# A change to a kernel

A Trainium2 kernel in raw Bass. Each change is traced through the code before it is run; then its result is given, and at the end why.

## The kernel

This version passes the check below. Parts that the changes do not touch are left out, as marked.

~~~python
from contextlib import ExitStack, contextmanager
import concourse.bass as bass
from concourse import mybir
ALU = mybir.AluOpType
ACT = mybir.ActivationFunctionType
AX = mybir.AxisListType.X
F32 = mybir.dt.float32
F32R = mybir.dt.float32r
I32 = mybir.dt.int32
U32 = mybir.dt.uint32
ds = bass.ds
P = 128
EPS = 1e-5
TOP = 2
DMA = 16
PAIR = 2
WQ = 4
class Steps:
    def __init__(self, eng, sem):
        self.eng, self.sem, self.n, self.base = eng, sem, 0, 0
    def mark(self, ins):
        ins.then_inc(self.sem, 1)
        self.n += 1
    def wait(self, apart=None):
        if apart:
            apart(self.eng, self.sem, self.base + self.n)
        else:
            self.eng.wait_ge(self.sem, self.base + self.n)
    @contextmanager
    def loop(self, trips, per):
        before = self.n
        with self.eng.Fori(0, trips) as i:
            self.base = i * per
            yield i
        assert self.n - before == per, f"{self.n - before} steps in the body, not {per}"
        self.base, self.n = 0, before + trips * per
def build_program(nc, x, ctx, Wq, bq, Wk, bk, router_w, gate_w, up_w, down_w, in_w, conv_w, conv_b,
                  xp_w, dtp_w, dtp_b, A_log, D_skip, gate2_w, w1, b1, w2, b2, out):
    B, L, DM = x.shape
    C = ctx.shape[2]
    CK = C // P
    T = L // P
    NT = B * T
    K = DM // P
    E, _, F = gate_w.shape
    FH = F // 2
    NS = A_log.shape[1]
    DI = in_w.shape[0]
    DC = DI // P
    R = dtp_w.shape[1]
    TAPS = conv_w.shape[2]
    XD = R + 2 * NS
    E2, _, FF = w1.shape
    FT = FF // P
    SLOT_TILES = B * L * TOP // P + E
    SLOTS = SLOT_TILES * P
    NP = NS // PAIR
    UB = DC * NP
    assert UB == 2 * NS
    assert DI == DM == L and SLOT_TILES == (B - 1) * NS and F == 2 * FH and TAPS == 4 and E == NS
    def dram(name, shape):
        return nc.dram_tensor(name, shape, F32, kind="Internal").ap()
# ... lines 63 to 69 left out
    top = ExitStack()
    with top:
        def sem(name):
            return top.enter_context(nc.semaphore(name))
        def sb(stack, name, shape, dt=F32):
            return stack.enter_context(nc.sbuf_tensor(name, shape, dt))
        DA = [top.enter_context(nc.psum_tensor(f"decay{i}", [P, PAIR, L], F32)) for i in range(2)]
        PS = [DA[i // 2][:, i % 2, :] for i in range(4)]
        PS += [top.enter_context(nc.psum_tensor(f"bank{i}", [P, 512], F32))[:] for i in range(4, 8)]
        YS, TURN, UP, DOWN = PS[4:8]
# ... lines 80 to 94 left out
        DT = sb(a, "DT", [P, B, DC, L])
        DTU = sb(a, "DTU", [P, B, DC, L])
        U = sb(a, "U", [P, DC, L])
# ... lines 98 to 104 left out
        SC = sb(a, "SC", [P, NT, E])
# ... lines 106 to 111 left out
        XP = sb(s, "XP", [P, DC, L + TAPS - 1])
        XH = sb(s, "XH", [P, DC, L])
        ZZ = sb(s, "ZZ", [P, DC, L])
        ND = sb(s, "ND", [P, DC, L])
        RL = sb(s, "RL", [P, DC, L])
# ... lines 117 to 132 left out
        QKT = sb(q, "QKT", [P, 2, L])
        XNT = sb(q, "XNT", [P, K, L])
        ATT = sb(q, "ATT", [P, K, L])
        PR = sb(q, "PR", [P, T, L])
        X1A = sb(q, "X1A", [P, T, DM])
        XN1 = sb(q, "XN1", [P, T, DM])
        XN = sb(q, "XN", [P, T, DM])
        XB = sb(q, "XB", [P, T, DM])
# ... lines 141 to 147 left out
        S = [sb(m, f"S{j}", [P, PAIR, L]) for j in range(NP)]
        Bb = [sb(m, f"Bb{j}", [P, PAIR, L]) for j in range(NP)]
        Cb = [sb(m, f"Cb{j}", [P, PAIR, L]) for j in range(NP)]
        r = ExitStack()
        tri = sb(r, "tri", [P, P])
        M8 = sb(r, "M8", [P, NT, 8])
        I8 = sb(r, "I8", [P, NT, 8], U32)
        IF = sb(r, "IF", [P, TOP, NT])
        OH = sb(r, "OH", [P, TOP, NT, E])
        MM = sb(r, "MM", [P, NT, E])
        PX = sb(r, "PX", [P, NT + 1, E])
        PO = sb(r, "PO", [P, NT, E])
        PSEL = sb(r, "PSEL", [P, TOP, NT, E])
        posf = sb(r, "posf", [P, TOP, NT])
        cnt = sb(r, "cnt", [P, E])
        cnti = sb(r, "cnti", [P, E], I32)
        tiles = sb(r, "tiles", [P, E])
        incl = sb(r, "incl", [P, E])
        off = sb(r, "off", [P, E])
        iota_j = sb(r, "iota_j", [P, SLOT_TILES])
        texf = sb(r, "texf", [P, SLOT_TILES])
        tokid = sb(r, "tokid", [P, NT])
        diff = sb(r, "diff", [P, NT])
        ex = sb(r, "ex", [P, NT])
        den = sb(r, "den", [P, NT])
        iota_r = sb(r, "iota_r", [P, P])
        jq = sb(r, "jq", [P, TOP, NT])
        jqi = sb(r, "jqi", [P, TOP, NT], I32)
        jf = sb(r, "jf", [P, TOP, NT])
        rf = sb(r, "rf", [P, TOP, NT])
        row_hot = sb(r, "row_hot", [P, TOP * NT, P])
        tile_hot = sb(r, "tile_hot", [P, TOP, NT, SLOT_TILES])
        cmpj = tile_hot[:, 0].rearrange("p t j -> p (t j)").rearrange("p (j e) -> p j e", e=E)
        r.close()
        f = ExitStack()
        WGU = [sb(f, f"WGU{i}", [P, 2, K, F]) for i in range(2)]
        WD = [sb(f, f"WD{i}", [FH, 2, DM]) for i in range(2)]
        XG = [sb(f, f"XG{i}", [P, DM]) for i in range(2)]
        XGT = [sb(f, f"XGT{i}", [P, K, P]) for i in range(2)]
        gcol = [sb(f, f"gcol{i}", [P, 1], I32) for i in range(2)]
        TG = [sb(f, f"TG{i}", [P, F]) for i in range(2)]
        HH = [sb(f, f"HH{i}", [P, F]) for i in range(2)]
        HT = [sb(f, f"HT{i}", [FH, 2, P]) for i in range(2)]
        YT = sb(f, "YT", [P, DM])
        f.close()
        m.close()
        g = ExitStack()
        X1 = sb(g, "X1", [P, T, DM])
        X2 = sb(g, "X2", [P, T, DM])
        X3 = sb(g, "X3", [P, T, DM])
        Y1 = sb(g, "Y1", [P, T, DM])
        Y2 = sb(g, "Y2", [P, T, DM])
        ZN = sb(g, "ZN", [P, T, DM])
        ZT = sb(g, "ZT", [P, T, DM])
        ZN3 = sb(g, "ZN3", [P, T, DM])
        XT3 = sb(g, "XT3", [P, K, L])
        norm3 = (sb(g, "stats3", [P, T, 6]), sb(g, "mv3", [P, T, 2]), sb(g, "vare3", [P, T]), sb(g, "rstd3", [P, T]))
        tsum = sb(g, "tsum", [P, E2])
        lsum = sb(g, "lsum", [P, E2])
        lmax = sb(g, "lmax", [P, 8])
        lidf = sb(g, "lidf", [P, TOP])
        lsel = sb(g, "lsel", [P, TOP, NT])
        loh = sb(g, "loh", [P, TOP, E2])
        ltmp = sb(g, "ltmp", [P, TOP, NT, E2])
        lme = sb(g, "lme", [P, NT])
        lden = sb(g, "lden", [P, NT])
        g.close()
        a.close()
        h = ExitStack()
        W1R = sb(h, "W1R", [P, TOP, K, FF])
        W2R = sb(h, "W2R", [P, TOP, FT, DM])
        W1H = [sb(h, f"W1H{i}", [P, K, P], F32R) for i in range(2)]
        W1L = [sb(h, f"W1L{i}", [P, K, P], F32R) for i in range(2)]
        W2H = [sb(h, f"W2H{i}", [P, DM], F32R) for i in range(2)]
        W2L = [sb(h, f"W2L{i}", [P, DM], F32R) for i in range(2)]
        HF = [sb(h, f"HF{i}", [P, L]) for i in range(2)]
        HFH = [sb(h, f"HFH{i}", [P, L], F32R) for i in range(2)]
        HFL = [sb(h, f"HFL{i}", [P, L], F32R) for i in range(2)]
        O = sb(h, "O", [P, T, DM])
# ... lines 227 to 229 left out
        XS = sb(h, "XS", [P, K // 2, L])
        XSH = [sb(h, f"XSH{i}", [P, K, L], F32R) for i in range(2)]
        XSL = [sb(h, f"XSL{i}", [P, K, L], F32R) for i in range(2)]
# ... lines 233 to 284 left out
        slots_ready = sem("slots_ready")
        bb_loaded = [sem(f"bb_loaded{j}") for j in range(NP)]
        cb_loaded = [sem(f"cb_loaded{j}") for j in range(NP)]
        ul_loaded = sem("ul_loaded")
        da_ready = sem("da_ready")
        dbu_ready = sem("dbu_ready")
        scan_done = sem("scan_done")
        hc_ready = sem("hc_ready")
        s_summed = sem("s_summed")
        us_ready = sem("us_ready")
        y_ready = sem("y_ready")
        gu_loaded = [sem(f"gu_loaded{i}") for i in range(2)]
        wd_loaded = [sem(f"wd_loaded{i}") for i in range(2)]
        gcol_ready = sem("gcol_ready")
        xg_loaded = [sem(f"xg_loaded{i}") for i in range(2)]
        xgt_ready = sem("xgt_ready")
        xgt_copied = sem("xgt_copied")
        up_ready = sem("up_ready")
        tg_ready = sem("tg_ready")
        gg_ready = sem("gg_ready")
        hh_ready = sem("hh_ready")
        ht_ready = sem("ht_ready")
        ht_copied = sem("ht_copied")
        down_ready = sem("down_ready")
        yt_ready = sem("yt_ready")
        yt_stored = sem("yt_stored")
        x1_loaded = sem("x1_loaded")
        pcol_ready = sem("pcol_ready")
        y_loaded = [sem(f"y{k}_loaded") for k in range(TOP)]
        part_ready = sem("part_ready")
        x2_ready = sem("x2_ready")
        var2_ready = sem("var2_ready")
        rstd2_ready = sem("rstd2_ready")
        var3_ready = sem("var3_ready")
        rstd3_ready = sem("rstd3_ready")
        zn_ready = sem("zn_ready")
        zt_ready = sem("zt_ready")
        gated = sem("gated")
        gt_ready = sem("gt_ready")
        x3_ready = sem("x3_ready")
        x3_stored = sem("x3_stored")
        xn3_ready = sem("xn3_ready")
        t3_ready = sem("t3_ready")
        t3_copied = sem("t3_copied")
        xt3_stored = sem("xt3_stored")
        lg_ready = sem("lg_ready")
        lg_copied = sem("lg_copied")
        tsum_ready = sem("tsum_ready")
        lsum_ready = sem("lsum_ready")
        lidx_ready = sem("lidx_ready")
        lme_ready = sem("lme_ready")
        lexp_ready = sem("lexp_ready")
        rwf_ready = sem("rwf_ready")
        w1_loaded = [sem(f"w1_loaded{i}") for i in range(WQ)]
        w2_loaded = [sem(f"w2_loaded{i}") for i in range(WQ)]
        b1_loaded = sem("b1_loaded")
        b1_t = sem("b1_t")
        b1_ready = sem("b1_ready")
        xs_loaded = sem("xs_loaded")
        xs_split = sem("xs_split")
        w1h_ready = sem("w1h_ready")
        w1l_ready = sem("w1l_ready")
        w2h_ready = sem("w2h_ready")
        w2l_ready = sem("w2l_ready")
        xsh_ready = sem("xsh_ready")
        hfh_ready = sem("hfh_ready")
        ob_ready = sem("ob_ready")
        up2_ready = sem("up2_ready")
        hf_ready = sem("hf_ready")
        hfl_ready = sem("hfl_ready")
        down2_done = sem("down2_done")
        y2_added = sem("y2_added")
        o_loaded = sem("o_loaded")
        out_stored = sem("out_stored")
        wait_regs = {}
        def wait_apart(eng, sem_, value):
            if not isinstance(value, int):
                reg = wait_regs.setdefault(eng.engine, None) or eng.alloc_register(f"wait_value_{len(wait_regs)}")
                wait_regs[eng.engine] = reg
                eng.reg_mov(reg, value)
                eng.wait_ge(const_ready, 2)
                value = reg
            eng.wait_ge(sem_, value)
        def bank(i, parts, cols):
            return PS[i][0:parts, 0:cols]
# ... lines 370 to 379 left out
        NAT_LOADS, SMALL_LOADS = 3, 11
        block = top.enter_context(nc.Block())
        @block.sync
        def _(sp):
# ... lines 384 to 399 left out
            def load_x(b):
                sp.dma_start(XB[:], x[ds(b, 1)].rearrange("b (t p) d -> p (b t) d", p=P)).then_inc(xb_loaded, DMA)
            def sequence_transfers(b, last):
                sp.wait_ge(u_ready, b + 1)
                sp.dma_start(u_dram[ds(b, 1)].rearrange("b p f -> (b p) f"),
                             U[:].rearrange("p c l -> p (c l)")).then_inc(u_spilled, DMA)
                sp.wait_ge(x1_ready, (b + 1) * T)
                if not last:
                    load_x(b + 1)
                sp.dma_start(x1_dram[ds(b * T, T)].rearrange("t p d -> p t d"), X1A[:]).then_inc(x1_stored, DMA)
# ... lines 410 to 420 left out
            def load_b(b, j):
                if not isinstance(b, int) or b:
                    sp.wait_ge(dbu_ready, b * UB + (j + 1 - NP))
                sp.dma_start(Bb[j][:], bc_dram[ds(b, 1), j * PAIR:(j + 1) * PAIR, :].to_broadcast([P, PAIR, L])
                             ).then_inc(bb_loaded[j], DMA)
            def load_c(b, j):
                if not isinstance(b, int) or b:
                    sp.wait_ge(hc_ready, b * UB + (j + 1 - NP))
                sp.dma_start(Cb[j][:], bc_dram[ds(b, 1), NS + j * PAIR:NS + (j + 1) * PAIR, :].to_broadcast([P, PAIR, L])
                             ).then_inc(cb_loaded[j], DMA)
            def load_u(b):
                sp.dma_start(U[:].rearrange("p c l -> p (c l)"),
                             u_dram[ds(b, 1)].rearrange("b p f -> (b p) f")).then_inc(ul_loaded, DMA)
            def load_expert(j0, n):
                j = j0 + n
                e = sp.value_load(tile_exp[0:1, ds(j, 1)], min_val=0, max_val=E - 1)
                sp.wait_ge(up_ready, j + 1)
                w = WGU[n % 2]
                sp.dma_start(w[:, 0], gate_w[ds(e, 1)].rearrange("e (p k) f -> (e p) k f", p=P)).then_inc(gu_loaded[n % 2], DMA)
                sp.dma_start(w[:, 1], up_w[ds(e, 1)].rearrange("e (p k) f -> (e p) k f", p=P)).then_inc(gu_loaded[n % 2], DMA)
                sp.wait_ge(down_ready, j + 1)
                sp.dma_start(WD[n % 2][:], down_w[ds(e, 1)].rearrange("e (p k) d -> (e p) k d", p=FH)).then_inc(wd_loaded[n % 2], DMA)
# ... lines 443 to 447 left out
            sp.wait_ge(score_copied, B)
            for j in range(NP):
                load_b(0, j)
                load_c(0, j)
            load_u(0)
            sp.wait_ge(tex_ready, 1)
            sp.wait_ge(slots_ready, 1)
            def mixture_steps(b, last):
                for n in range(NS):
                    if n + 1 < NS:
                        load_expert(b * NS - NS, n + 1)
                    elif not last:
                        load_expert(b * NS, 0)
                    if n == 0:
                        load_b(b, NP - 2)
                        load_b(b, NP - 1)
                    if n < 3:
                        load_c(b, 2 * n + 2)
                        load_c(b, 2 * n + 3)
                    if n == 2:
                        sp.wait_ge(s_summed, b * UB)
                        load_u(b)
                    if n >= NS - 3 and not last:
                        load_b(b + 1, 2 * (n - NS + 3))
                        load_b(b + 1, 2 * (n - NS + 3) + 1)
                    if n == NS - 1 and not last:
                        load_c(b + 1, 0)
                        load_c(b + 1, 1)
            load_expert(0, 0)
            for j in range(NP - 2):
                load_b(1, j)
            load_c(1, 0)
# ... lines 480 to 483 left out
            def load_x1(b):
                sp.dma_start(X1[:], x1_dram[ds(b * T, T)].rearrange("t p d -> p t d")).then_inc(x1_loaded, DMA)
            def combine_transfers(b, ahead):
                sp.wait_ge(x3_ready, (b + 1) * T)
                sp.dma_start(x3_dram[ds(b * T, T)].rearrange("t p d -> p t d"), X3[:]).then_inc(x3_stored, DMA)
                if ahead > 1:
                    sp.wait_ge(x2_ready, (b + 2) * T)
                    load_x1(b + 2)
                sp.wait_ge(t3_copied, (b + 1) * T)
                sp.dma_start(xt_dram[ds(b, 1)].rearrange("b p f -> (b p) f"),
                             XT3[:].rearrange("p k l -> p (k l)")).then_inc(xt3_stored, DMA)
# ... lines 495 to 505 left out
            def load_xs(tb, i):
                if tb + i:
                    sp.wait_ge(xs_split, 2 * tb + i)
                sp.dma_start(XS[:].rearrange("p k l -> p (k l)"), xt_dram[tb, :, i * K // 2 * L:(i + 1) * K // 2 * L]
                             ).then_inc(xs_loaded, DMA)
# ... lines 511 to 515 left out
            FQ = FF // WQ
            def load_w1(k, i):
                sp.dma_start(W1R[:, k, :, i * FQ:(i + 1) * FQ], w1[ds(ev[k], 1), :, i * FQ:(i + 1) * FQ].rearrange(
                    "e (k p) f -> p (e k) f", p=P)).then_inc(w1_loaded[i], DMA)
# ... lines 520 to 547 left out
        def _(pool):
# ... lines 549 to 559 left out
            def rstd_of(count, ready, done):
                pool.wait_ge(ready, count)
                pool.tensor_tensor(rstd[:], vare[:], minus_half[:], ALU.pow).then_inc(done, 1)
# ... lines 563 to 567 left out
            rstd_of(2 * B, var_ready, rstd_ready)
            pool.wait_ge(score_copied, B)
            pool.wait_ge(x1_stored, B * DMA + DMA)
            pool.wait_ge(xn1_stored, B * DMA + DMA)
            pool.wait_ge(bc_stored, B * DMA + DMA)
            pool.wait_ge(dt_ready, B)
            pool.affine_select(out=tri[:], in_=ones[:], compare_op=ALU.is_gt, fill=0.0, base=0,
                               pattern=[[1, P]], channel_multiplier=-1).then_inc(const_ready, 1)
            pool.iota(iota_j[:], pattern=[[1, SLOT_TILES]], base=0, channel_multiplier=0,
                      allow_small_or_imprecise_dtypes=True).then_inc(const_ready, 1)
            pool.iota(tokid[:], pattern=[[P, NT]], base=0, channel_multiplier=1,
                      allow_small_or_imprecise_dtypes=True).then_inc(const_ready, 1)
            pool.iota(iota_r[:], pattern=[[1, P]], base=0, channel_multiplier=0,
                      allow_small_or_imprecise_dtypes=True).then_inc(const_ready, 1)
            def dbu(b, c, j):
                u = c * NP + j
                if c == 0:
                    wait_apart(pool, bb_loaded[j], b * DMA + DMA)
                    if not isinstance(b, int):
                        pool.wait_ge(const_ready, 2)
                if not isinstance(b, int) or b or c:
                    wait_apart(pool, s_summed, b * UB + (u + 1 - NP))
                pool.tensor_tensor(S[j][:], DTU[:, ds(b, 1), c, :].to_broadcast([P, PAIR, L]), Bb[j][:],
                                   ALU.mult).then_inc(dbu_ready, 1)
            def gather(j0, n):
                j = j0 + n
                pool.wait_ge(xgt_ready, j + 1)
                pool.tensor_copy(gcol[n % 2][:], slot_tok[:, ds(j, 1)]).then_inc(gcol_ready, 1)
                wait_apart(pool, gcol_ready, j + 1)
                pool.indirect_dma_start(out=XG[n % 2][:], out_offset=None, in_=xn_dram,
                                        in_offset=bass.IndirectOffsetOnAxis(ap=gcol[n % 2][:, 0:1], axis=0)
                                        ).then_inc(xg_loaded[n % 2], DMA)
            for c in range(DC):
                for j in range(NP):
                    dbu(0, c, j)
            def mixture_steps(b, last):
                for n in range(NS):
                    for u in (2 * n, 2 * n + 1):
                        dbu(b, u // NP, u % NP)
                    if n + 2 < NS:
                        gather(b * NS - NS, n + 2)
                    elif not last:
                        gather(b * NS, n + 2 - NS)
            pool.wait_ge(slots_ready, 1)
            gather(0, 0)
            gather(0, 1)
            with pool.Fori(1, B - 1) as b:
                mixture_steps(b, False)
            mixture_steps(B - 1, True)
            def gather_y(b, k, y, count):
                pool.tensor_copy(pcol[k][:], pos[:, k, ds(b * T, T)]).then_inc(pcol_ready, 1)
                wait_apart(pool, pcol_ready, count)
                for t in range(T):
                    pool.indirect_dma_start(
                        out=y[:, t, :], out_offset=None, in_=y_dram,
                        in_offset=bass.IndirectOffsetOnAxis(ap=pcol[k][:, t:t + 1], axis=0)).then_inc(y_loaded[k], DMA)
            def rstd_of_z(b):
                pool.wait_ge(var2_ready, b + 1)
                pool.tensor_tensor(rstd[:], vare[:], minus_half[:], ALU.pow).then_inc(rstd2_ready, 1)
            def combine_pool(b, ahead):
                if ahead > 1:
                    pool.wait_ge(part_ready, (b + 2) * T)
                    gather_y(b + 2, 0, Y1, b * TOP + (2 * TOP + 1))
                pool.wait_ge(var3_ready, b + 1)
                pool.tensor_tensor(norm3[3][:], norm3[2][:], minus_half[:], ALU.pow).then_inc(rstd3_ready, 1)
                if ahead > 0:
                    rstd_of_z(b + 1)
                if ahead > 1:
                    pool.wait_ge(x2_ready, (b + 2) * T)
                    gather_y(b + 2, 1, Y2, b * TOP + (2 * TOP + 2))
            pool.wait_ge(yt_stored, SLOT_TILES * DMA + DMA)
            pool.wait_ge(y_ready, B * DC)
            gather_y(0, 0, Y1, 1)
            gather_y(0, 1, Y2, 2)
            pool.wait_ge(part_ready, T)
            gather_y(1, 0, Y1, 3)
            rstd_of_z(0)
            pool.wait_ge(x2_ready, T)
            gather_y(1, 1, Y2, 4)
            with pool.Fori(0, B - 2) as b:
                combine_pool(b, 2)
            combine_pool(B - 2, 1)
# ... lines 650 to 663 left out
        def _(act):
# ... lines 665 to 671 left out
            def copy_xin(b):
                for c in range(DC):
                    act.wait_ge(xin_ready, b * DC + (c + 1))
                    act.copy(XP[:, c, TAPS - 1:], PS[c][:]).then_inc(xp_ready, 1)
            def copy_t(count, dst, i):
                act.wait_ge(t_ready, count)
                act.copy(dst, PS[4 + i % 2][:].rearrange("p (k c) -> p k c", k=K)).then_inc(t_copied, 1)
            def sequence_act(b, last):
                act.wait_ge(qk_ready, b + 1)
                for w in range(2):
# ... lines 682 to 700 left out
                for c in range(DC):
                    act.wait_ge(r_ready, b * DC + (c + 1))
                    act.activation(ZZ[:, c, :], PS[c][:], ACT.Abs, bias=dtB[:, c:c + 1]).then_inc(abs_ready, 1)
                act.wait_ge(abs_ready, b * DC + DC)
                act.activation(ZZ[:], ZZ[:], ACT.Exp, scale=-1.0).then_inc(z_ready, 1)
                wait_apart(act, score_ready, b + 1)
                act.copy(SC[:, ds(b * T, T), :], PS[6][:, 0:T * E].rearrange("p (t e) -> p t e", t=T)
                         ).then_inc(score_copied, 1)
                act.wait_ge(w_ready, b * 2 + 2)
                act.activation(ZZ[:], XH[:], ACT.Ln).then_inc(ln_ready, 1)
                if not last:
                    copy_xin(b + 1)
            act.wait_ge(const_ready, 5)
            copy_xin(0)
            with act.Fori(0, B - 1) as b:
                sequence_act(b, False)
            sequence_act(B - 1, True)
            act.wait_ge(diff_ready, 1)
            act.activation(ex[:], diff[:], ACT.Exp).then_inc(ex_ready, 1)
            def decay(b, u):
                c, j = u // NP, u % NP
                if not isinstance(b, int) or b or u >= 2:
                    act.wait_ge(hc_ready, b * UB + (u - 1))
                act.copy(DA[j % 2][:, :, 0:1], zero[:])
                for i in range(PAIR):
                    ins = act.activation(
                        DA[j % 2][:, i, 1:], DT[:, ds(b, 1), c, 1:].rearrange("p b l -> p (b l)"),
                        ACT.Exp, scale=negA[:, c, j * PAIR + i:j * PAIR + i + 1])
                ins.then_inc(da_ready, 1)
            def copy_xg(j0, n):
                j = j0 + n
                act.wait_ge(xgt_ready, j + 3)
                act.copy(XGT[n % 2][:], TURN[:].rearrange("p (k t) -> p k t", k=K)).then_inc(xgt_copied, 1)
            def tanh_g(j0, n):
                act.wait_ge(up_ready, j0 + (n + 3))
                act.activation(TG[n % 2][:], UP[:, 0:F], ACT.Tanh, scale=0.5).then_inc(tg_ready, 1)
            def copy_ht(j0, n):
                act.wait_ge(ht_ready, j0 + (n + 1))
                act.copy(HT[n % 2][:], TURN[0:FH, 0:2 * P].rearrange("p (k t) -> p k t", k=2)).then_inc(ht_copied, 1)
            def copy_y(j0, n):
                j = j0 + n
                act.wait_ge(down_ready, j + 3)
                act.wait_ge(yt_stored, j * DMA + DMA)
                act.copy(YT[:], DOWN[:]).then_inc(yt_ready, 1)
            def store_y(j0, n):
                j = j0 + n
                act.wait_ge(yt_ready, j + 2)
                act.dma_start(y_dram[ds(j * P, P), :], YT[:]).then_inc(yt_stored, DMA)
            def scale_u(b, c):
                if c == 0:
                    act.wait_ge(ul_loaded, b * DMA + DMA)
                act.activation(U[:, c, :], U[:, c, :], ACT.Copy, scale=skip[:, c:c + 1]).then_inc(us_ready, 1)
            def take_y(b, c):
                wait_apart(act, s_summed, b * UB + (c + 1) * NP)
                act.copy(DTU[:, ds(b, 1), c, :].rearrange("p b l -> p (b l)"), YS[:]).then_inc(y_ready, 1)
            act.wait_ge(dt_ready, B)
            for u in range(UB):
                decay(0, u)
                if u % NP == NP // 2:
                    scale_u(0, u // NP)
                if u % NP == 3 and u > NP:
                    take_y(0, u // NP - 1)
            act.wait_ge(slots_ready, 1)
            act.sem_inc(yt_ready, 1)
            act.sem_inc(yt_stored, DMA)
            def mixture_steps(b, last):
                j0 = b * NS - NS
                for n in range(NS):
                    decay(b, 2 * n + 1)
                    copy_ht(j0, n)
                    if n == 1:
                        take_y(b - 1, DC - 1)
                    elif n % (NP // 2) == 1:
                        take_y(b, n // (NP // 2) - 1)
                    if 3 <= n < 3 + DC:
                        scale_u(b, n - 3)
                    if n:
                        copy_y(j0, n - 1)
                        store_y(j0, n - 1)
                    if n + 1 < NS:
                        tanh_g(j0, n + 1)
                        decay(b, 2 * n + 2)
                    elif not last:
                        tanh_g(j0 + NS, 0)
                        decay(b + 1, 0)
                    if n + 2 < NS:
                        copy_xg(j0, n + 2)
                    elif not last:
                        copy_xg(j0 + NS, n + 2 - NS)
                copy_y(j0, NS - 1)
                store_y(j0, NS - 1)
# ... lines 792 to 799 left out
            def silu_z(b):
                for c in range(DC):
                    act.wait_ge(zn_ready, b * DC + (c + 1))
                    act.activation(ZT[:, c, :], ZN[:, c, :], ACT.Silu).then_inc(zt_ready, 1)
            def combine_act(b, ahead):
                if ahead:
                    silu_z(b + 1)
                act.wait_ge(xt3_stored, b * DMA + DMA)
                for t in range(T):
                    act.wait_ge(t3_ready, b * T + (T + t + 1))
                    act.copy(XT3[:, :, t * P:(t + 1) * P],
                             PS[4 + t % 2][:].rearrange("p (k c) -> p k c", k=K)).then_inc(t3_copied, 1)
                wait_apart(act, lg_ready, b + 1)
                act.copy(logits[:, ds(b * T, T), :],
                         PS[6][:, 0:T * E2].rearrange("p (t e) -> p t e", t=T)).then_inc(lg_copied, 1)
# ... lines 815 to 826 left out
                    def split_w1(f):
                        if f % (FT // WQ) == 0:
                            act.wait_ge(w1_loaded[f // (FT // WQ)], e * DMA + DMA)
                        act.wait_ge(up2_ready, it + (f + 1))
                        act.copy(W1H[f % 2][:], W1R[:, ds(e, 1), :, f * P:(f + 1) * P].rearrange(
                            "p e k f -> p (e k) f")).then_inc(w1h_ready, 1)
                    def split_w2(f):
                        if f % (FT // WQ) == 0:
                            act.wait_ge(w2_loaded[f // (FT // WQ)], e * DMA + DMA)
                        act.wait_ge(down2_done, it + (f + 1))
                        act.copy(W2H[f % 2][:], W2R[:, ds(e, 1), f, :].rearrange("p e d -> p (e d)")
                                 ).then_inc(w2h_ready, 1)
                    def gelu(f):
                        wait_apart(act, up2_ready, it + (f + 3))
                        act.activation(HF[f % 2][:], PS[4 + f % 2][:], ACT.Gelu_apprx_tanh,
                                       bias=b1T[:, ds(e, 1), f:f + 1].rearrange("p e f -> p (e f)")).then_inc(hf_ready, 1)
# ... lines 843 to 851 left out
        def _(dve):
            step = Steps(dve, dve_step)
            dve.wait_ge(small_loaded, SMALL_LOADS * DMA)
            def layernorm(src, dst, count, ready, got, done):
# ... lines 856 to 866 left out
                for t in range(T):
                    ins = dve.tensor_scalar(dst[:, t, :], src[:, t, :], mv[:, t, 0:1], rstd[:, t:t + 1],
                                            ALU.subtract, ALU.mult)
                ins.then_inc(done, 1)
            def layernorm_x(b):
                dve.wait_ge(xb_loaded, b * DMA + DMA)
                layernorm(XB, XN, b * 2 + 1, var_ready, rstd_ready, xn_ready)
            def softmax(b):
                def row_max(t):
                    dve.wait_ge(e_ready, b * T + (t + 1))
                    step.mark(dve.tensor_reduce(nmax[:, t:t + 1], PS[6 + t % 2][:], AX, ALU.max))
                    step.wait()
                    dve.tensor_scalar(nneg[:, t:t + 1], nmax[:, t:t + 1], -1.0, None, ALU.mult).then_inc(nneg_ready, 1)
                def normalize(t):
                    dve.wait_ge(exp_ready, b * T + (t + 1))
                    step.mark(dve.reciprocal(rinv[:, t:t + 1], rsum[:, t:t + 1]))
                    step.wait()
                    dve.tensor_scalar(PR[:, t, :], PR[:, t, :], rinv[:, t:t + 1], None, ALU.mult).then_inc(p_ready, 1)
                row_max(0)
                row_max(1)
# ... lines 887 to 890 left out
            def convolve(b):
                for c in range(DC):
                    dve.wait_ge(xp_ready, b * DC + (c + 1))
                    step.mark(dve.tensor_scalar(XH[:, c, :], XP[:, c, TAPS - 1:], convW[:, c, TAPS - 1:TAPS],
                                                convB[:, c:c + 1], ALU.mult, ALU.add))
                for j in range(TAPS - 1):
                    for c in range(DC):
                        if c == 0:
                            step.wait()
                        ins = dve.scalar_tensor_tensor(XH[:, c, :], XP[:, c, j:j + L], convW[:, c, j:j + 1],
                                                       XH[:, c, :], ALU.mult, ALU.add)
                        if j < TAPS - 2:
                            step.mark(ins)
                ins.then_inc(xh_ready, 1)
            def positive_part(b):
                for c in range(DC):
                    dve.wait_ge(dtp_ready, b * DC + (c + 1))
                    dve.tensor_scalar(RL[:, c, :], PS[c][:], dtB[:, c:c + 1], 0.0, ALU.add, ALU.max).then_inc(r_ready, 1)
            def softplus(b):
# ... lines 910 to 919 left out
                step.wait()
                dve.tensor_tensor(dtu, dt, U[:], ALU.mult).then_inc(dt_ready, 1)
            def sequence_dve(b, last):
                softmax(b)
                convolve(b)
# ... lines 925 to 931 left out
                positive_part(b)
                if not last:
                    layernorm_x(b + 1)
                softplus(b)
# ... lines 936 to 939 left out
            def do(ins):
                step.mark(ins)
                step.wait()
# ... lines 943 to 966 left out
            do(dve.reciprocal(rwt[:, 0, :], den[:]))
            do(dve.tensor_tensor(rwt[:, 1, :], ex[:], rwt[:, 0, :], ALU.mult))
            dve.wait_ge(rank_ready, 1)
            do(dve.memset(PX[:, 0, :], 0.0))
            totals = DOWN[:, 0:NT * E].rearrange("p (t e) -> p t e", t=NT)
            for t in range(NT):
                do(dve.tensor_tensor(PX[:, t + 1, :], PX[:, t, :], totals[:, t, :], ALU.add))
            do(dve.tensor_tensor(PO[:], PX[:, 0:NT, :], UP[:, 0:NT * E].rearrange("p (t e) -> p t e", t=NT), ALU.add))
            do(dve.tensor_scalar(cnt[:], PX[:, NT, :], (P - 1) / 2, 1 / P, ALU.add, ALU.mult))
            do(dve.tensor_copy(cnti[:], cnt[:]))
            do(dve.tensor_copy(tiles[:], cnti[:]))
            do(dve.tensor_tensor_scan(incl[:], ones[:, 0:E], tiles[:], 0.0, ALU.mult, ALU.add))
            do(dve.tensor_tensor(off[:], incl[:], tiles[:], ALU.subtract))
            do(dve.tensor_scalar(off[:], off[:], float(P), None, ALU.mult))
            do(dve.tensor_tensor(PO[:], PO[:], off[:].rearrange("p (o e) -> p o e", o=1).to_broadcast([P, NT, E]), ALU.add))
            for k in range(TOP):
                ins = dve.tensor_tensor(PSEL[:, k], OH[:, k], PO[:], ALU.mult)
            do(ins)
            for k in range(TOP):
# ... lines 986 to 993 left out
            do(dve.tensor_scalar(texf[:], texf[:], float(E - 1), None, ALU.min))
            dve.tensor_copy(tile_exp[:], texf[:]).then_inc(tex_ready, 1)
            do(dve.tensor_scalar(jq[:], posf[:], -(P - 1) / 2, 1 / P, ALU.add, ALU.mult))
            do(dve.tensor_copy(jqi[:], jq[:]))
            do(dve.tensor_copy(jf[:], jqi[:]))
            do(dve.scalar_tensor_tensor(rf[:], jf[:], -float(P), posf[:], ALU.mult, ALU.add))
            dve.tensor_tensor(row_hot[:], iota_r[:].rearrange("p (o c) -> p o c", o=1).to_broadcast([P, TOP * NT, P]),
                              rf[:].rearrange("p k (t o) -> p (k t) o", o=1).to_broadcast([P, TOP * NT, P]),
                              ALU.is_equal).then_inc(hot_ready, 1)
            for k in range(TOP):
                ins = dve.tensor_tensor(
                    tile_hot[:, k], iota_j[:].rearrange("p (o j) -> p o j", o=1).to_broadcast([P, NT, SLOT_TILES]),
                    jf[:, k, :].rearrange("p (t o) -> p t o", o=1).to_broadcast([P, NT, SLOT_TILES]), ALU.is_equal)
            do(ins)
            for k in range(TOP):
                dve.tensor_tensor(
                    tile_hot[:, k], tile_hot[:, k], tokid[:].rearrange("p (t o) -> p t o", o=1).to_broadcast([P, NT, SLOT_TILES]),
                    ALU.mult).then_inc(hot_ready, 1)
            def scan(b, u):
                j = u % NP
                dve.wait_ge(da_ready, b * UB + (u + 1))
                dve.wait_ge(dbu_ready, b * UB + (u + 1))
                flat = DA[j % 2][:].rearrange("p i l -> p (i l)")
                dve.tensor_tensor_scan(flat, flat, S[j][:].rearrange("p i l -> p (i l)"), 0.0,
                                       ALU.mult, ALU.add).then_inc(scan_done, 1)
            def read_out(b, u):
                j = u % NP
                if u < NP:
                    dve.wait_ge(cb_loaded[j], b * DMA + DMA)
                dve.wait_ge(scan_done, b * UB + (u + 1))
                dve.tensor_tensor(S[j][:], DA[j % 2][:], Cb[j][:], ALU.mult).then_inc(hc_ready, 1)
            def gate_h(j0, n):
                dve.wait_ge(tg_ready, j0 + (n + 1))
                dve.scalar_tensor_tensor(TG[n % 2][:], TG[n % 2][:], 1.0, UP[:, 0:F], ALU.add,
                                         ALU.mult).then_inc(gg_ready, 1)
            def finish_h(j0, n):
                dve.wait_ge(gg_ready, j0 + (n + 1))
                dve.scalar_tensor_tensor(HH[n % 2][:], TG[n % 2][:], 0.5, UP[:, F:2 * F], ALU.mult,
                                         ALU.mult).then_inc(hh_ready, 1)
            for u in range(UB):
                scan(0, u)
                read_out(0, u)
                if u == 1:
                    dve.wait_ge(slots_summed, 1)
                    dve.tensor_copy(slot_tok[:], TURN[:, 0:SLOT_TILES]).then_inc(slots_ready, 1)
            def mixture_steps(b, last):
                j0 = b * NS - NS
                for n in range(NS):
                    scan(b, 2 * n)
                    read_out(b, 2 * n)
                    scan(b, 2 * n + 1)
                    if n + 1 < NS:
                        gate_h(j0, n + 1)
                    elif not last:
                        gate_h(j0 + NS, 0)
                    read_out(b, 2 * n + 1)
                    if n + 1 < NS:
                        finish_h(j0, n + 1)
                    elif not last:
                        finish_h(j0 + NS, 0)
            gate_h(0, 0)
            finish_h(0, 0)
            with dve.Fori(1, B - 1) as b:
                mixture_steps(b, False)
            mixture_steps(B - 1, True)
            def statistics(src, norm, ready):
                stats, mv, vare, _ = norm
                for t in range(T):
                    ins = dve.bn_stats(stats[:, t, :], src[:, t, :])
                step.mark(ins)
                step.wait(apart=wait_apart)
                for t in range(T):
                    ins = dve.bn_aggr(mv[:, t, :], stats[:, t, :])
                step.mark(ins)
                step.wait()
                dve.tensor_scalar(vare[:].rearrange("p (t o) -> p t o", o=1), mv[:, :, 1:2], EPS, None,
                                  ALU.add).then_inc(ready, 1)
            def normalized(dst, src, norm, got, count, done):
                _, mv, _, rstd = norm
                dve.wait_ge(got, count)
                for t in range(T):
                    dve.tensor_scalar(dst[:, t, :], src[:, t, :], mv[:, t, 0:1], rstd[:, t:t + 1],
                                      ALU.subtract, ALU.mult).then_inc(done, 1)
            def add_first(b):
                dve.wait_ge(x1_loaded, b * DMA + DMA)
                dve.wait_ge(y_loaded[0], b * (T * DMA) + T * DMA)
                for t in range(T):
                    dve.scalar_tensor_tensor(X1[:, t, :], Y1[:, t, :], rwt[:, 0, ds(b * T + t, 1)], X1[:, t, :],
                                             ALU.mult, ALU.add).then_inc(part_ready, 1)
            def add_second(b):
                dve.wait_ge(y_loaded[1], b * (T * DMA) + T * DMA)
                for t in range(T):
                    dve.wait_ge(part_ready, b * T + (t + 1))
                    dve.scalar_tensor_tensor(X2[:, t, :], Y2[:, t, :], rwt[:, 1, ds(b * T + t, 1)], X1[:, t, :],
                                             ALU.mult, ALU.add).then_inc(x2_ready, 1)
                dve.wait_ge(x2_ready, b * T + T)
                statistics(X2, norm, var2_ready)
            def combine(b, ahead):
                dve.wait_ge(x3_stored, b * DMA + DMA)
                for t in range(T):
                    dve.wait_ge(gt_ready, b * T + (t + 1))
                    dve.tensor_tensor(X3[:, t, :].rearrange("p (c d) -> p c d", c=DC),
                                      PS[t][:].rearrange("p (c d) -> p c d", c=DC),
                                      DTU[:, ds(b, 1), :, t * P:(t + 1) * P].rearrange("p b c d -> p (b c) d"),
                                      ALU.mult).then_inc(gated, 1)
                for t in range(T):
                    dve.wait_ge(gated, b * T + (t + 1))
# ... lines 1101 to 1131 left out
            for k in range(TOP):
                ins = dve.tensor_tensor(ltmp[:, k], logits[:], loh[:, k:k + 1, :].to_broadcast([P, NT, E2]), ALU.mult)
            do(ins)
            for k in range(TOP):
# ... lines 1136 to 1143 left out
            dve.tensor_tensor(rwf[:], lsel[:], lme[:].rearrange("p (o t) -> p o t", o=1).to_broadcast([P, TOP, NT]),
                              ALU.mult).then_inc(rwf_ready, 1)
            dve.sem_inc(y2_added, 1)
            def split_x(tb, i):
                if tb >= 2:
                    dve.wait_ge(up2_ready, (tb - 1) * (TOP * FT) + 2)
                hi, lo = (w[tb % 2][:, ds(i * (K // 2), K // 2), :] for w in (XSH, XSL))
                dve.wait_ge(xs_loaded, i * DMA + (2 * tb + 1) * DMA)
                dve.tensor_copy(hi, XS[:]).then_inc(xsh_ready, 1)
                dve.wait_ge(xsh_ready, i + (2 * tb + 1))
                dve.tensor_tensor(lo, XS[:], hi.bitcast(F32), ALU.subtract).then_inc(xs_split, 1)
            for i in range(2):
                split_x(0, i)
            for tb in range(B):
                with dve.Fori(0, TOP) as e:
# ... lines 1159 to 1169 left out
                    for t in range(T):
                        w = rwf[:, ds(e, 1), tb * T + t:tb * T + t + 1].rearrange("p e t -> p (e t)")
                        dve.scalar_tensor_tensor(O[:, t, :], b2b[:, ds(e, 1), :].rearrange("p e d -> p (e d)"), w,
                                                 O[:, t, :], ALU.mult, ALU.add).then_inc(ob_ready, 1)
                    dve.wait_ge(down2_done, it + (FT + 2))
                    for t in range(T):
                        w = rwf[:, ds(e, 1), tb * T + t:tb * T + t + 1].rearrange("p e t -> p (e t)")
                        dve.wait_ge(ob_ready, e * T + (tb * (TOP * T) + t + 1))
                        ins = dve.scalar_tensor_tensor(O[:, t, :], PS[t][:], w, O[:, t, :], ALU.mult, ALU.add)
                    ins.then_inc(y2_added, 1)
                    dve.wait_ge(y2_added, e + (tb * TOP + 2))
        @block.tensor
        def _(pe):
# ... lines 1183 to 1196 left out
            def in_proj(b):
                for c in range(DC):
                    for k in range(CK):
                        ins = pe.matmul(PS[c][:], inT[:, k, c * P:(c + 1) * P], ctxT[:, k, ds(b * L, L)],
                                        start=(k == 0), stop=(k == CK - 1))
                    ins.then_inc(xin_ready, 1)
            def four_transposes(src, i, count):
                for k in range(K):
                    ins = pe.transpose(PS[4 + i % 2][:, k * P:(k + 1) * P], src[:, k * P:(k + 1) * P], ident[:])
                ins.then_inc(count, 1)
            def sequence_pe(b, last):
                for w in range(2):
                    for k in range(CK):
# ... lines 1210 to 1212 left out
                def turn_values(t):
                    if t >= 2:
                        pe.wait_ge(t_copied, b * 12 + (t - 1))
                    four_transposes(XN[:, t, :], t, t_ready)
# ... lines 1217 to 1257 left out
                pe.wait_ge(abs_ready, b * DC + DC)
                if not last:
                    in_proj(b + 1)
                pe.wait_ge(score_copied, b + 1)
# ... lines 1262 to 1266 left out
            pe.wait_ge(const_ready, 6)
            pe.matmul(UP[:, 0:NT * E], tri[:], MM[:].rearrange("p t e -> p (t e)"), start=True, stop=True)
            pe.matmul(DOWN[:, 0:NT * E], ones[:], MM[:].rearrange("p t e -> p (t e)"), start=True,
                      stop=True).then_inc(rank_ready, 1)
# ... lines 1271 to 1279 left out
            def add_states(b, u):
                c, j = u // NP, u % NP
                pe.wait_ge(hc_ready, b * UB + (u + 1))
                if j == 0 and not (isinstance(b, int) and b * DC + c == 0):
                    pe.wait_ge(y_ready, b * DC + c)
                for i in range(PAIR):
                    for t in range(T):
                        ins = pe.matmul(YS[:, t * P:(t + 1) * P], S[j][:, i, t * P:(t + 1) * P], ident[:],
                                        start=(j + i + t == 0), stop=False, is_transpose=True, skip_group_check=True)
                if j == NP - 1:
                    pe.wait_ge(us_ready, b * DC + c + 1)
                    for t in range(T):
# ... lines 1292 to 1294 left out
            def turn_x(j0, n):
                xg = XG[n % 2][:].rearrange("p (q k) -> p k q", k=K)
                pe.wait_ge(xg_loaded[n % 2], block_of(j0, DMA) + (n // 2 + 1) * DMA)
                if isinstance(j0, int) and j0 + n == 1:
                    pe.wait_ge(xgt_copied, 1)
                elif not (isinstance(j0, int) and j0 + n == 0):
                    pe.wait_ge(ht_copied, j0 + (n - 1))
                for k in range(K):
                    ins = pe.transpose(TURN[:, k * P:(k + 1) * P], xg[:, k, :], ident[:])
                ins.then_inc(xgt_ready, 1)
            def up(j0, n):
                pe.wait_ge(xgt_copied, j0 + (n + 1))
                pe.wait_ge(gu_loaded[n % 2], block_of(j0, 2 * DMA) + (n // 2 + 1) * 2 * DMA)
                for k in range(K):
                    ins = pe.matmul(UP[:, 0:2 * F].rearrange("p (g f) -> p g f", g=2), XGT[n % 2][:, k, :],
                                    WGU[n % 2][:, :, k, :], start=(k == 0), stop=(k == K - 1))
                ins.then_inc(up_ready, 1)
            def turn_h(j0, n, last):
                hh = HH[n % 2][:].rearrange("p (q k) -> p k q", k=2)
                pe.wait_ge(hh_ready, j0 + (n + 1))
                if not last:
                    pe.wait_ge(xgt_copied, j0 + (n + 2))
                for k in range(2):
                    ins = pe.transpose(TURN[0:FH, k * P:(k + 1) * P], hh[:, k, :], ident[:])
                ins.then_inc(ht_ready, 1)
            def down(j0, n):
                pe.wait_ge(ht_copied, j0 + (n + 1))
                pe.wait_ge(wd_loaded[n % 2], block_of(j0, DMA) + (n // 2 + 1) * DMA)
                pe.wait_ge(yt_ready, j0 + (n + 1))
                for k in range(2):
                    ins = pe.matmul(DOWN[:], HT[n % 2][:, k, :], WD[n % 2][:, k, :], start=(k == 0), stop=(k == 1))
                ins.then_inc(down_ready, 1)
            def block_of(j0, per):
                return j0 * (per // 2)
            def mixture_steps(b, last):
                j0 = b * NS - NS
                for n in range(NS):
                    turn_h(j0, n, last and n == NS - 1)
                    if n + 1 < NS:
                        up(j0, n + 1)
                    elif not last:
                        up(j0 + NS, 0)
                    if n:
                        add_states(b, 2 * n - 2)
                    else:
                        add_states(b - 1, UB - 2)
                    if n + 2 < NS:
                        turn_x(j0, n + 2)
                    elif not last:
                        turn_x(j0 + NS, n + 2 - NS)
                    if n:
                        add_states(b, 2 * n - 1)
                    else:
                        add_states(b - 1, UB - 1)
                    down(j0, n)
            for u in range(UB - 2):
                add_states(0, u)
            pe.wait_ge(slots_ready, 1)
# ... lines 1353 to 1357 left out
            mixture_steps(B - 1, True)
            add_states(B - 1, UB - 2)
            add_states(B - 1, UB - 1)
            def turn_gated(b):
                for c in range(DC):
                    pe.wait_ge(zt_ready, b * DC + (c + 1))
                    for t in range(T):
                        ins = pe.transpose(PS[t][:, c * P:(c + 1) * P], ZT[:, c, t * P:(t + 1) * P], ident[:])
                        if c == DC - 1:
                            ins.then_inc(gt_ready, 1)
# ... lines 1368 to 1401 left out
                    def up(f):
                        pe.wait_ge(w1l_ready, it + (f + 1))
                        for k in range(K):
                            for i, (w, v) in enumerate(((W1H, XSH), (W1H, XSL), (W1L, XSH))):
                                ins = pe.matmul(PS[4 + f % 2][:], w[f % 2][:, k, :], v[half][:, k, :],
                                                start=(k == 0 and i == 0), stop=(k == K - 1 and i == 2))
                        ins.then_inc(up2_ready, 1)
                    def down(f):
                        pe.wait_ge(hfl_ready, it + (f + 1))
                        pe.wait_ge(w2l_ready, it + (f + 1))
                        if f == 0:
                            pe.wait_ge(y2_added, tb * TOP + e + 1)
                        for t in range(T):
                            for i, (u_, w) in enumerate(((HFH, W2H), (HFH, W2L), (HFL, W2H))):
                                ins = pe.matmul(PS[t][:], u_[f % 2][:, t * P:(t + 1) * P], w[f % 2][:],
                                                start=(f == 0 and i == 0), stop=(f == FT - 1 and i == 2))
                        ins.then_inc(down2_done, 1)
# ... lines 1419 to 1426 left out
_INS = ['x', 'ctx_1024', 'L0_xattn_Wq', 'L0_xattn_bq', 'L0_xattn_Wk', 'L0_xattn_bk', 'L0_ffn_router_w',
# ... lines 1428 to 1430 left out
def kernel(**inputs):
# ... lines 1432 to 1437 left out
    for name in _INS:
        a = _np.ascontiguousarray(inputs[name])
        arrays[f"in_{name}"] = a
        args.append(nc.dram_tensor(f"in_{name}", a.shape, _mybir.dt.from_np(a.dtype), kind="ExternalInput").ap())
    args.append(nc.dram_tensor("out_x", inputs["x"].shape, _mybir.dt.float32, kind="ExternalOutput").ap())
# ... lines 1443 to 1446 left out
~~~

## The check

Each version is built for the chip and then run in the instruction-level simulator with its race detector on. The run must end, and the outputs must be finite and agree with the reference within bounds. A version can fail by a data race, a semaphore race, a deadlock, NaN or inf, wrong values, a read of memory that it has not written, or a refusal by the build. The simulator fills memory that was never written with NaN and refuses most reads of bytes that still belong to an earlier tile.

## Change 1, to the kernel above

~~~diff
--- before.py
+++ after.py
@@ -320,6 +320,7 @@
         zn_ready = sem("zn_ready")
         zt_ready = sem("zt_ready")
         gated = sem("gated")
+        uh_ready = sem("uh_ready")
         gt_ready = sem("gt_ready")
         x3_ready = sem("x3_ready")
         x3_stored = sem("x3_stored")
@@ -600,10 +601,22 @@
             for c in range(DC):
                 for j in range(NP):
                     dbu(0, c, j)
+            def finish_h(j0, n):
+                pool.wait_ge(uh_ready, j0 + (n + 1))
+                pool.wait_ge(gg_ready, j0 + (n + 1))
+                pool.tensor_tensor(HH[n % 2][:], TG[n % 2][:], HH[n % 2][:], ALU.mult).then_inc(hh_ready, 1)
             def mixture_steps(b, last):
+                j0 = b * NS - NS
                 for n in range(NS):
-                    for u in (2 * n, 2 * n + 1):
-                        dbu(b, u // NP, u % NP)
+                    for u in (2 * n + 2, 2 * n + 3):
+                        if u < UB:
+                            dbu(b, u // NP, u % NP)
+                        elif not last:
+                            dbu(b + 1, 0, u - UB)
+                    if n + 1 < NS:
+                        finish_h(j0, n + 1)
+                    elif not last:
+                        finish_h(j0 + NS, 0)
                     if n + 2 < NS:
                         gather(b * NS - NS, n + 2)
                     elif not last:
@@ -611,6 +624,9 @@
             pool.wait_ge(slots_ready, 1)
             gather(0, 0)
             gather(0, 1)
+            dbu(1, 0, 0)
+            dbu(1, 0, 1)
+            finish_h(0, 0)
             with pool.Fori(1, B - 1) as b:
                 mixture_steps(b, False)
             mixture_steps(B - 1, True)
@@ -733,6 +749,7 @@
                 act.copy(XGT[n % 2][:], TURN[:].rearrange("p (k t) -> p k t", k=K)).then_inc(xgt_copied, 1)
             def tanh_g(j0, n):
                 act.wait_ge(up_ready, j0 + (n + 3))
+                act.activation(HH[n % 2][:], UP[:, F:2 * F], ACT.Copy, scale=0.5).then_inc(uh_ready, 1)
                 act.activation(TG[n % 2][:], UP[:, 0:F], ACT.Tanh, scale=0.5).then_inc(tg_ready, 1)
             def copy_ht(j0, n):
                 act.wait_ge(ht_ready, j0 + (n + 1))
@@ -1026,10 +1043,6 @@
                 dve.wait_ge(tg_ready, j0 + (n + 1))
                 dve.scalar_tensor_tensor(TG[n % 2][:], TG[n % 2][:], 1.0, UP[:, 0:F], ALU.add,
                                          ALU.mult).then_inc(gg_ready, 1)
-            def finish_h(j0, n):
-                dve.wait_ge(gg_ready, j0 + (n + 1))
-                dve.scalar_tensor_tensor(HH[n % 2][:], TG[n % 2][:], 0.5, UP[:, F:2 * F], ALU.mult,
-                                         ALU.mult).then_inc(hh_ready, 1)
             for u in range(UB):
                 scan(0, u)
                 read_out(0, u)
@@ -1047,12 +1060,7 @@
                     elif not last:
                         gate_h(j0 + NS, 0)
                     read_out(b, 2 * n + 1)
-                    if n + 1 < NS:
-                        finish_h(j0, n + 1)
-                    elif not last:
-                        finish_h(j0 + NS, 0)
             gate_h(0, 0)
-            finish_h(0, 0)
             with dve.Fori(1, B - 1) as b:
                 mixture_steps(b, False)
             mixture_steps(B - 1, True)
~~~

### Trace

1. The hunks in order.
 - A semaphore `uh_ready` is added.
 - Pool gains `finish_h`: it waits on `uh_ready` and `gg_ready`, then multiplies TG by HH in place into HH and increments `hh_ready`. The `dbu` calls in `mixture_steps` move two units ahead and can reach batch b+1.
 - Pool's prologue gains `dbu(1,0,0)`, `dbu(1,0,1)` and `finish_h(0,0)`.
 - `tanh_g` on ACT first copies `UP[:, F:2*F]`, times 0.5, into HH.
 - DVE's `finish_h`, its calls and its self-wait on `gg_ready` go.

2. Sizes. `UB == 2*NS` with `UB = DC*NP` and `NP = NS/2` gives DC = 4, so L = DM = 512 and T = K = 4. `SLOT_TILES = 8B + E = (B-1)*NS` fits B = 4, NS = 16, NP = 8, UB = 32, 48 slot tiles. SP's loads at `n >= NS - 3` plus NP-2 and NP-1 make exactly 8 Bb tiles, which agrees.

3. Operand legality. GPSIMD has no path to PSUM, as the Trainium skill's PSUM page states. Pool's new operands are TG, HH and HH, all SBUF fp32 `[P, F]`. The PSUM half of UP is read by ACT, which may do so. `ACT.Copy` with a scale is already used in `scale_u`, here with an immediate. Shapes agree: `[P, F]` on both sides.

4. Values. Before: HH = (TG · 0.5) · up, with TG = (tanh + 1) · gate. After: HH = TG · (0.5 · up). Scaling by 0.5 is exact apart from underflow, so the values agree.

5. Is HH written before Pool reads it, and by the same index? `tanh_g(j0, n)` writes `HH[n % 2]` and increments `uh_ready`; `finish_h(j0, n)` waits for `j0 + n + 1`. First trip: value 1, after ACT's first copy. Last: j = 47, value 48. The call `tanh_g(0, 0)` lies in left-out lines 792 to 799, but the unchanged `gate_h(0, 0)` needs `tg_ready` 1, which only `tanh_g` increments, so the call must exist. Each copy pairs with one tanh, so the two counts match.

6. Can ACT overwrite HH while PE still transposes the older contents? ACT for tile 2 writes HH[0]; its last reader is `turn_h(0)`. ACT waits `up_ready >= 2 + 3 = 5`. Load_expert's wait `up_ready >= j + 1` and tanh's `j + 3` show a starting offset of 2, so 5 means up(2) has completed. PE issues turn_h(0), up(1), turn_h(1), up(2) in that order, and the Trainium skill's TensorE page says matmuls start and end in program order. The write is ordered.

7. TG. ACT's tanh for tile 2 overwrites TG[0], which Pool's finish_h(0) now reads. up(2) follows turn_h(1), which waits `hh_ready >= 2`, Pool's finish_h(1), issued after finish_h(0). More directly, turn_h(0) on PE already waited `hh_ready >= 1`. Ordered through PE.

8. UP, the bank with three visitors. PE's up(n+1) overwrites what ACT's copy, ACT's tanh and DVE's gate_h read. up(n+1) follows turn_h(n), which waits hh_ready(n), whose instruction waited on both `uh_ready` and `gg_ready`; gate_h itself waited for `tg_ready`. All three readers are finished. Could ACT's copy and DVE's gate_h read the bank together? gate_h waits for the tanh, issued after the copy on ACT, a strict FIFO queue by the PSUM page; the tanh's completion stands behind the copy. No overlap is left.

9. What went with DVE's removed wait? It ordered gate_h before finish_h. Pool's `wait_ge(gg_ready, j0 + (n + 1))` replaces it across engines. Nothing else on DVE in `mixture_steps` reads TG or HH in between. Later DVE writes over the same bytes (the `g` tensors) sit behind `y_loaded`, whose gathers wait `yt_stored >= 48*16 + 16`, and so behind every down. X1's first load is in left-out lines 495 to 505 and does not involve the change.

10. Do HH's bytes still belong to the routing tensors of `r` when ACT writes? ACT passes `slots_ready`, incremented by DVE's copy of TURN after `slots_summed`, behind the one-hot work on DVE and PE. ACT's write to TG at the same moment has the same cover, and HH needs no further one.

11. dbu order and counts. Batch 0: u = 0..31. Prologue: (1,0), (1,1). Step n of b = 1: n = 0 gives 2, 3; n = 14 gives 30, 31; n = 15 gives u = 32, 33, so `dbu(b + 1, 0, 0)` and `(…, 0, 1)`, with `u - UB` = 0, 1. The last batch stops at 31 because `last` is set. Sequence and `dbu_ready` counts are unchanged, so scan's waits still name the right increment. `bb_loaded` is tested at c == 0 for every j, at (b+1)·16+16 for the next batch.

12. Deadlock through the Bb loads. Prologue `dbu(1,0,0)` needs `load_b(1,0)`, which SP issues after `load_expert(0,0)` and a wait of dbu_ready 25: satisfied by batch 0. It also needs s_summed 25, add_states(0,24), inside PE's `range(UB - 2)`. That loop needs neither finish_h nor the gathers. Step 15: `dbu(b+1,0)` needs SP's step 13, which needs down(12); PE's step 12 needs hh of 12 (Pool step 11) and gather 14 (Pool step 12). Earlier, so no cycle. Step 2 of the next batch needs Bb[6], loaded at SP's n = 0 behind the previous down(15); that needs gather 1 of the new batch, at Pool's step 15. Earlier too.

13. Deadlock through S and the gate. Pool step n, u = 2n+3, needs s_summed of add_states(2n-5), which PE runs in step n-2 after turn_x(n), whose gather Pool issued at step n-2. finish_h(n+1) at Pool step n needs gate_h(n+1), which on DVE follows scan(2n+1); its dbu was at Pool step n-1. It also needs up(n+1) after turn_h(n), hh from Pool step n-1. With the old dbu placement this same step would have held scan's input; the two-unit shift keeps it earlier. ACT's decay(2n+1) before tanh_g(n+1) needs read_out(2n-1), DVE step n-1. Every edge points backward.

14. First finish_h(0,0): needs up(0,0), hence gather(0,0) and the first weight load, both issued before. Pool's gather(0,1) waits on an `xgt_ready` increment offset by 2, as copy_xg's `j + 3` shows. It proceeds.

15. Semaphores and Pool ordering. `hh_ready` has one incrementing engine, `uh_ready` one. The in-place multiply reads and writes the same partitions, so the Q7 cores do not cross. Two plain loop-valued waits in a row also occur in DVE's `scan`.

16. No fault was found. The riskiest access is ACT's new write to HH while PE may still transpose it, closed by `act.wait_ge(up_ready, j0 + (n + 3))` behind turn_h on PE's queue. The next risk, Pool's program order against DVE, is closed by the shifted `dbu`. The forecast is a pass.

Verdict before the run: it passes the check (chance of passing: 89 in 100).

### Result

The version passed the check. It also gave the right result on a Trainium2 chip.

## Why change 1 passed

A near version was refused by the build:

~~~text
AssertionError: ran out of SBUF while allocating tensor YT (dt.float32[128, 512]); need 2048B, have 832B (base=228512, top=229344)
  line 1452, in kernel: build_program(nc, *args)
  line 192, in build_program: YT = sb(f, "YT", [P, DM])
  line 75, in sb: return stack.enter_context(nc.sbuf_tensor(name, shape, dt))
~~~

From that version to this one:

~~~diff
--- before.py
+++ after.py
@@ -187,5 +187,4 @@
         gcol = [sb(f, f"gcol{i}", [P, 1], I32) for i in range(2)]
         TG = [sb(f, f"TG{i}", [P, F]) for i in range(2)]
-        UH = [sb(f, f"UH{i}", [P, F]) for i in range(2)]
         HH = [sb(f, f"HH{i}", [P, F]) for i in range(2)]
         HT = [sb(f, f"HT{i}", [FH, 2, P]) for i in range(2)]
@@ -606,5 +605,5 @@
                 pool.wait_ge(uh_ready, j0 + (n + 1))
                 pool.wait_ge(gg_ready, j0 + (n + 1))
-                pool.tensor_tensor(HH[n % 2][:], TG[n % 2][:], UH[n % 2][:], ALU.mult).then_inc(hh_ready, 1)
+                pool.tensor_tensor(HH[n % 2][:], TG[n % 2][:], HH[n % 2][:], ALU.mult).then_inc(hh_ready, 1)
             def mixture_steps(b, last):
                 j0 = b * NS - NS
@@ -751,6 +750,6 @@
             def tanh_g(j0, n):
                 act.wait_ge(up_ready, j0 + (n + 3))
+                act.activation(HH[n % 2][:], UP[:, F:2 * F], ACT.Copy, scale=0.5).then_inc(uh_ready, 1)
                 act.activation(TG[n % 2][:], UP[:, 0:F], ACT.Tanh, scale=0.5).then_inc(tg_ready, 1)
-                act.activation(UH[n % 2][:], UP[:, F:2 * F], ACT.Copy, scale=0.5).then_inc(uh_ready, 1)
             def copy_ht(j0, n):
                 act.wait_ge(ht_ready, j0 + (n + 1))
~~~

The easiest place to break is HH. It is now scratch for the half of `up` as well as the result, so ACT could write it while PE is still transposing the older tile. `act.wait_ge(up_ready, j0 + (n + 3))` keeps it right: for tile 2 it means up(2) is done. PE issues turn_h(0) before up(2), and the TensorE page has matmuls complete in program order. Pool's multiply is ordered by `uh_ready` and `gg_ready`.

The copy stands before the tanh in `tanh_g`, so `tg_ready`, which gate_h waits for, comes after ACT's read of UP. The PSUM page makes two engines on one bank and quadrant at the same time an error. The near version placed the copy after the tanh; whether that overlaps gate_h was not run, since its build stopped.

What stopped it is space. Its two `UH` tiles of `[P, F]` take 8F bytes per partition. YT needed 2048 B and had 832, a shortage of 1216. F is not printed, but the 512-column UP bank holds 2F columns, so F is at most 256 and the tiles at most 2048 B. Without them YT fits, as the passing build shows. The deciding rule is the allocator's, in the message: base=228512, top=229344. Reusing HH adds no bytes.

The trace in hindsight. The order of HH (step 6) and of the UP readers (step 8) decided it; both hold when recounted. Steps 11 to 13 also recount: `dbu(1, 0, 0)` needs s_summed 32 + 1 - 8 = 25, and PE's first loop runs 30 units.



Step 5 inferred `tanh_g(0, 0)` from left-out lines. Step 10 rested partly on the left-out `slots_summed` code, step 9 on the unseen first X1 load, and `s_summed` is incremented in unseen lines of add_states. The simulator pass settles those doubts for this version, and the chip run gave the right result. The trace made no space sum; the change adds no tile, so none was owed.

To carry over. When a change moves part of a step to another engine and reuses the result buffer as scratch to save SBUF, check that the new writer's wait already covers the old contents' last reader, and that its PSUM read is issued before the instruction whose semaphore releases the next engine onto that bank.
